# A change to a kernel

A Trainium2 kernel in raw Bass. Each change is traced through the code before it is run; then its result is given, and at the end why.

## The inputs

From the reference program:

~~~python
kernel_name = 'mk_xattn_ffn_d1_seqx_r4_ad2f57'
~~~

The reference program's inputs, by name, type and shape:

~~~text
x: float32 [4, 512, 512]
ctx_2048: float32 [4, 512, 512]
L0_xattn_Wq: float32 [512, 512]
L0_xattn_bq: float32 [512]
L0_xattn_Wkv: float32 [512, 1024]
L0_xattn_bkv: float32 [1024]
L0_xattn_Wp: float32 [512, 512]
L0_xattn_bp: float32 [512]
L0_ffn_router_w: float32 [32, 512]
L0_ffn_expert_bias: float32 [32]
L0_ffn_gate_w: float32 [32, 256, 512]
L0_ffn_up_w: float32 [32, 256, 512]
L0_ffn_down_w: float32 [32, 512, 256]
L0_ffn_shared_gate_w: float32 [256, 512]
L0_ffn_shared_up_w: float32 [256, 512]
L0_ffn_shared_down_w: float32 [512, 256]
~~~

## The kernel

This version passes the check below. Parts that the changes do not touch are left out, as marked.

~~~python
import math
from contextlib import ExitStack
import concourse.bass as bass
from concourse import mybir
F32 = mybir.dt.float32
BF16 = mybir.dt.bfloat16
F16 = mybir.dt.float16
I32 = mybir.dt.int32
U32 = mybir.dt.uint32
I8 = mybir.dt.int8
U8 = mybir.dt.uint8
U16 = mybir.dt.uint16
ACT = mybir.ActivationFunctionType
ALU = mybir.AluOpType
AX = mybir.AxisListType
P = 128
ROUND = 1.5 * 2.0 ** 23
def attention_and_experts(nc, x, ctx_in, wq, wkv, wp, biases, bv, router, ebias, moe_w, out):
    T, D = x.shape
    TK = ctx_in.shape[0]
    DC = D // P
    HD = 32
    H = D // HD
    TT = T // P
    KT = TK // P
    GK = KT // DC
    E = router.shape[1] // DC
    I = D // 2
    TOP = 4
    EW = moe_w.shape[2]
    HALF = TK // 2
    LAG = 7
    BEHIND = 3
    OUT_AT = (9, 10, 11, 13, 14)
    NS = 4
    SURE = T * TOP // P
    RT = SURE + E
    NT = RT + 8
    RING = 8
    FREE_RING = 5
    SHARED = TT
    LIST_AT = (9, 10, 11, 12)
    AHEAD = 2
    SHARED_PIECES = 4
    SHARED_AT = (5, 6, 7, 8)
    QSCALE = 1.0 / math.sqrt(HD)
    LN255 = math.log(255.0)
    EPS = 1e-5
    PAIR = 2 * H
    xn2_dram = nc.dram_tensor("xn2_dram", (T, D + E), F32, kind="Internal").ap()
    xn_dram = nc.dram_tensor("xn_dram", (T, D), F32, kind="Internal").ap()
    with ExitStack() as es:
        def sb(name, shape, dt):
            return es.enter_context(nc.sbuf_tensor(name, shape, dt))
        psS = [es.enter_context(nc.psum_tensor(f"psS{c}", [P, HALF], F32)) for c in range(2)]
        psAV = [es.enter_context(nc.psum_tensor(f"psAV{c}", [P, D], F32)) for c in range(2)]
        psT = es.enter_context(nc.psum_tensor("psT", [P, D], F32))
        psP = es.enter_context(nc.psum_tensor("psP", [P, D], F32))
        ident = sb("ident", [P, P], F32)
        identb = sb("identb", [P, P], BF16)
        ones3 = sb("ones3", [3, P], BF16)
        bias3 = sb("bias3", [3, 3 * D], BF16)
        logits = sb("logits", [P, TT, E], F32)
        neghalf = sb("neghalf", [P, 1], F32)
        upper = sb("upper", [P, P], BF16)
        onesb = sb("onesb", [P, P], BF16)
        ebias_sb = sb("ebias_sb", [P, E], F32)
        count = sb("count", [P, P], F32)
        count_i = sb("count_i", [P, P], I32)
        count_h = sb("count_h", [P, P], F16)
        part = sb("part", [P, 1], F32)
        part_i = sb("part_i", [P, 1], I32)
        own_rows = sb("own_rows", [P, SHARED], I32)
        WORDS = 50900
        mem = sb("mem", [P, WORDS], F32)
        at = [0]
        def cut(words, dt=F32):
            a = mem[:, at[0]:at[0] + words]
            at[0] += words
            assert at[0] <= WORDS, at[0]
            return a if dt == F32 else a.bitcast(dt)
        kT = cut(H * TK // 2, BF16).rearrange("p (h k) -> p h k", h=H)
        v = cut(KT * D // 2, BF16).rearrange("p (n d) -> p n d", n=KT)
        wq_sb = cut(DC * D).rearrange("p (c n) -> p c n", c=DC)
        wp_sb = cut(DC * D).rearrange("p (c n) -> p c n", c=DC)
        router_sb = cut(DC * E).rearrange("p (c e) -> p c e", c=DC)
        bvT = cut(DC)
        svm = cut(DC)
        vmax = cut(2 * DC)[:, 0:DC]
        sv = cut(DC)
        rv = cut(DC)
        xt = cut(D)
        xr = cut(D)
        xn = cut(D)
        xnT = cut(D).rearrange("p (c t) -> p c t", c=DC)
        qst = cut(H * P // 2, BF16).rearrange("p (h j d) -> p h j d", h=H, j=4)
        q8 = cut(D // 4, I8)
        bst = cut(6)
        mv = cut(2)
        ve = [cut(1) for _ in range(2)]
        rstd = [cut(1) for _ in range(2)]
        shift = [cut(4)[:, 0:1] for _ in range(2)]
        amax, rc, rz = cut(H), cut(H), cut(H)
        sq = [cut(H) for _ in range(2)]
        nsq = [cut(H) for _ in range(2)]
        Z = [cut(H) for _ in range(2)]
        x1_stats = cut(8)
        x1_sum, x1_squares, minus_mean = x1_stats[:, 0:1], x1_stats[:, 1:2], x1_stats[:, 2:3]
        M = cut(2 * NS)
        NB = cut(NS)
        phase_start = at[0]
        ct = [cut(D) for _ in range(4)]
        cT = cut(DC * 4 * P).rearrange("p (c t) -> p c t", c=DC)
        vTb = mem[:, phase_start:phase_start + DC * TK // 2].bitcast(BF16).rearrange("p (c t) -> p c t", c=DC)
        bias_at = H * TK // 2
        bias_sb = mem[0:1, bias_at:bias_at + 3 * D]
        bias_rows = mem[0:1, bias_at + 3 * D:bias_at + 3 * 3 * D].bitcast(BF16)[:, 0:9 * D].rearrange(
            "p (r n) -> p r n", r=3)
        vT = cut(DC * TK).rearrange("p (c t) -> p c t", c=DC)
        vT8 = cut(DC * TK // 4, I8).rearrange("p (c t) -> p c t", c=DC)
        qT0 = mem[:, at[0]:at[0] + H * P // 2].bitcast(BF16).rearrange("p (h q) -> p h q", h=H)
        ks = [cut(D) for _ in range(2)]
        behind_keys = at[0]
        k8 = cut(D // 4, I8)
        kr = cut(D)
        kamax, ksc, krc = cut(H), cut(H), cut(H)
        kst = [cut(H * P // 2, BF16).rearrange("p (h j d) -> p h j d", h=H, j=4) for _ in range(2)]
        wkv_sb = cut(DC * 2 * D).rearrange("p (c n) -> p c n", c=DC)
        x_buf = (xt, xr, cut(D), logits[:].rearrange("p t e -> p (t e)"))
        at[0] = phase_start
        pb = [cut(TK // 2, BF16).rearrange("p (j b q) -> p j b q", b=2, q=P) for _ in range(NS)]
        S = [cut(TK) for _ in range(NS)]
        an = cut(D)
        anT = cut(D).rearrange("p (c t) -> p c t", c=DC)
        x1 = cut(D)
        xn2 = cut(D)
        at[0] = behind_keys
        p8 = [cut(TK // 4, U8) for _ in range(NS)]
        pT = [cut(TK // 4, U16) for _ in range(NS)]
        xn2T = cut(D).rearrange("p (c t) -> p c t", c=DC)
        qT = [qT0, cut(H * P // 2, BF16).rearrange("p (h q) -> p h q", h=H)]
        at[0] = 0
        MU = 4
        shared_w = cut(EW)
        xg = [cut(D + E) for _ in range(MU)]
        xT = [cut(D).rearrange("p (c t) -> p c t", c=DC) for _ in range(2)]
        gu = [cut(2 * I) for _ in range(2)]
        sg = [cut(I) for _ in range(2)]
        hid = [cut(I) for _ in range(2)]
        hT = [cut(I).rearrange("p (c t) -> p c t", c=I // P) for _ in range(2)]
        y_all = cut(MU * D)
        y = [y_all[:, l * D:(l + 1) * D] for l in range(MU)]
        assert at[0] <= 12 * TK // 2
        absl, ex, u, lnu, inv, score, sel, full, prod, share = (
            cut(TT * E).rearrange("p (t e) -> p t e", t=TT) for _ in range(10))
        onehot = [cut(TT * E).rearrange("p (t e) -> p t e", t=TT) for _ in range(TOP)]
        maskb = cut(TT * E // 2, BF16)
        top8 = cut(TT * 8).rearrange("p (t k) -> p t k", t=TT)
        top8i = cut(TT * 8, U32).rearrange("p (t k) -> p t k", t=TT)
        topf = cut(TT * TOP).rearrange("p (t k) -> p t k", t=TT)
        slotf, slot_n = (cut(TOP * TT).rearrange("p (k t) -> p k t", k=TOP) for _ in range(2))
        slot_i = cut(TOP * TT // 2, F16).rearrange("p (k t) -> p k t", k=TOP)
        share_sum = cut(TT)
        tiles_of, ends, base, ones_e = cut(E), cut(E), cut(E), cut(E)
        ends_i = cut(E, I32)
        extraf = cut(1)
        extra_sb = cut(1, I32)
        ends_col = cut(1)
        passed_hot = cut(NT // 2, BF16)
        te_sb = cut(NT, I32)
        pad_of, token_id = cut(NT), cut(TT)
        rows_sb = cut(NT, I32)
        rows_by = rows_sb.rearrange("p (g l) -> p g l", l=MU)
        tile_rows = [cut(2, I32) for _ in range(MU)]
        kept = [cut(1) for _ in range(2)]
        assert at[0] <= (H * TK + KT * D) // 2
        ring = cut(RING * EW)
        lists = ring[:, FREE_RING * EW:RING * EW]
        place_words, named_words = TT * P // 2, TT * NT // 2
        place_hot = [lists[:, i * place_words:(i + 1) * place_words].bitcast(F16).rearrange("p (t i) -> p t i", t=TT)
                     for i in range(2)]
        lists = lists[:, 2 * place_words:]
        named = [lists[:, i * named_words:(i + 1) * named_words].bitcast(F16).rearrange("p (t n) -> p t n", t=TT)
                 for i in range(2)]
        assert 2 * place_words + 2 * named_words <= (RING - FREE_RING) * EW
        bankK = (psP[:], psAV[1][:], psAV[0][:], psS[0][:, D:2 * D])
        bankT = psT[:]
        def bank_of(k):
            return psAV[0][:] if isinstance(k, int) and k <= AHEAD else bankT
        bankH = psP[:, 0:I]
        bankG = (psS[0][:, 0:D], psS[0][:, D:2 * D])
        bankY = (psS[1][:, 0:D], psS[1][:, D:2 * D])
        bankR = psAV[0][:]
        bankX = psAV[1][:]
        bankL = psAV[0][:, 0:NT]
        def sem(name):
            return es.enter_context(nc.semaphore(name))
        attn_done = sem("attn_done")
        attn_ev = sem("attn_ev")
        attn_mm = sem("attn_mm")
        attn_tr = sem("attn_tr")
        av_done = sem("av_done")
        bias_in = sem("bias_in")
        bias_moved = sem("bias_moved")
        bias_part = sem("bias_part")
        key_bias_moved = sem("key_bias_moved")
        bias_ready = sem("bias_ready")
        bias_split = sem("bias_split")
        c_ev = sem("c_ev")
        c_tr = sem("c_tr")
        constants_ready = sem("constants_ready")
        down_mm = sem("down_mm")
        exp_done = sem("exp_done")
        gu_mm = sem("gu_mm")
        gu_ready = sem("gu_ready")
        hT_ready = sem("hT_ready")
        h_ready = sem("h_ready")
        h_tr = sem("h_tr")
        k_amax = sem("k_amax")
        k_high = sem("k_high")
        k_low = sem("k_low")
        k_mid = sem("k_mid")
        k_mm = sem("k_mm")
        k_ready = sem("k_ready")
        k_recip = sem("k_recip")
        k_rest = sem("k_rest")
        k_scale = sem("k_scale")
        k_whole = sem("k_whole")
        logits_cp = sem("logits_cp")
        passed = sem("passed")
        probs_ready = sem("probs_ready")
        q8_ready = sem("q8_ready")
        q_amax = sem("q_amax")
        spread_zero = sem("spread_zero")
        q_recip = sem("q_recip")
        q_scale = sem("q_scale")
        q_spread = sem("q_spread")
        query_ev = sem("query_ev")
        query_mm = sem("query_mm")
        query_tr = sem("query_tr")
        r_abs = sem("r_abs")
# ... lines 242 to 256 left out
        v8_ready = sem("v8_ready")
# ... lines 258 to 263 left out
        v_whole = sem("v_whole")
# ... lines 265 to 296 left out
        half_max = [sem(f"half_max_{i}") for i in range(2)]
        keys_moved = [sem(f"keys_moved_{i}") for i in range(2)]
        ln_ag = sem("ln_ag")
        ln_bn = sem("ln_bn")
        mean_ready = sem("mean_ready")
        x1_squared = sem("x1_squared")
        ln_root = [sem(f"ln_root_{i}") for i in range(2)]
        expert_in = [sem(f"expert_in_{i}") for i in range(RING)]
        added = sem("added")
        own_in = [sem(f"own_in_{i}") for i in range(MU)]
        probs_moved = [sem(f"probs_moved_{i}") for i in range(NS)]
        queries_moved = [sem(f"queries_moved_{i}") for i in range(2)]
        minus_ready = sem("minus_ready")
        scores_made = [sem(f"scores_made_{i}") for i in range(2)]
        tokens_in = [sem(f"tokens_in_{i}") for i in range(4)]
        y_stored = [sem(f"y_stored_{i}") for i in range(2)]
        def due(value):
            return not isinstance(value, int) or value > 0
        def apart(eng, value):
            if not isinstance(value, int):
                eng.sem_inc(passed, 1)
        def there(t):
            return not isinstance(t, int) or 0 <= t < TT
        def within(n):
            return not isinstance(n, int) or 0 <= n < TT * H
        block = es.enter_context(nc.Block())
        def bc(ap, n):
            return ap.unsqueeze(2).to_broadcast([P, ap.shape[1], n])
        def hv(ap):
            return ap.rearrange("p (h d) -> p h d", h=H)
        def query_bank(t):
            return psS[1][:, D:2 * D] if isinstance(t, int) and t == 0 else psP[:]
        def pe_query(pe, t, stage):
            if not there(t):
                return
            if stage == 0:
                pe.wait_ge(xn_in, 16 * (t + 1))
                if due(t - 3):
                    pe.wait_ge(router_ev, t - 3)
                if due(t):
                    pe.wait_ge(query_ev, t)
                if due(t - 2):
                    pe.wait_ge(attn_ev, t - 2)
                for c in range(DC):
                    last = nc.tensor.transpose(psT[:, c * P:(c + 1) * P], xn[:, c * P:(c + 1) * P], ident[:])
                last.then_inc(query_tr, 1)
            else:
                c = stage - 1
                if c == 0:
                    pe.wait_ge(query_ev, t + 1)
                    if due(t):
                        pe.wait_ge(q8_ready, t)
                    if due(t - 3):
                        pe.wait_ge(logits_cp, t - 3)
                    nc.tensor.matmul(query_bank(t), ones3[:], bias3[:, 0:D], start=True, stop=False)
                last = nc.tensor.matmul(query_bank(t), xnT[:, c, :], wq_sb[:, c, :], start=False, stop=(c == DC - 1))
                if c == DC - 1:
                    last.then_inc(query_mm, 1)
        def pe_finish(pe, t, stage, bank):
            if not there(t):
                return
            if stage == 0:
                pe.wait_ge(attn_done, t + 1)
                pe.wait_ge(query_ev, t + 3 if not isinstance(t, int) else min(t + 3, TT))
                for c in range(DC):
                    last = nc.tensor.transpose(psT[:, c * P:(c + 1) * P], an[:, c * P:(c + 1) * P], ident[:])
                last.then_inc(attn_tr, 1)
            elif stage == 1:
                pe.wait_ge(x_again, 16 * (t + 1))
                nc.tensor.matmul(bank[:], ident[:], xr, start=True, stop=False)
                nc.tensor.matmul(bank[:], ones3[:], bias3[:, 2 * D:3 * D], start=False, stop=False)
            else:
                c = stage - 2
                if c == 0:
                    pe.wait_ge(attn_ev, t + 1)
                last = nc.tensor.matmul(bank[:], anT[:, c, :], wp_sb[:, c, :], start=False, stop=(c == DC - 1))
                if c == DC - 1:
                    last.then_inc(attn_mm, 1)
        def pe_route(pe, t, stage):
            if not there(t):
                return
            if stage == 0:
                pe.wait_ge(xn2_ready, t + 1)
                pe.wait_ge(attn_ev, t + 2 if not isinstance(t, int) else min(t + 2, TT))
                for c in range(DC):
                    last = nc.tensor.transpose(psT[:, c * P:(c + 1) * P], xn2[:, c * P:(c + 1) * P], ident[:])
                last.then_inc(router_tr, 1)
            else:
                pe.wait_ge(router_ev, t + 1)
                pe.wait_ge(q8_ready, t + 4 if not isinstance(t, int) else min(t + 4, TT))
                for c in range(DC):
                    last = nc.tensor.matmul(psP[:, 0:E], xn2T[:, c, :], router_sb[:, c, :],
                                            start=(c == 0), stop=(c == DC - 1))
                last.then_inc(router_mm, 1)
        def pe_step(pe, tt, l):
            n, p, h = PAIR * tt + l, l // H, l % H
            t = 2 * tt + p
            def scores(c, m, pm, hm):
                if due(m):
                    pe.wait_ge(half_max[c], m)
                for k in range(HALF // D):
                    last = nc.tensor.matmul(psS[c][:, k * D:(k + 1) * D], qT[pm][:, hm, :],
                                            kT[:, hm, c * HALF + k * D:c * HALF + (k + 1) * D],
                                            start=True, stop=True)
                last.then_inc(scores_made[c], 1)
            if there(t):
                if h == 0:
                    pe.wait_ge(queries_moved[p], 16 * (tt + 1))
                scores(0, n, p, h)
            if not isinstance(n, int) or 0 <= n - LAG < TT * H:
                ho, slot, bank = (h - LAG) % H, (l - LAG) % NS, psAV[p if h >= LAG else 1 - p]
                if isinstance(n, int) and n == LAG:
                    pe.wait_ge(v_moved, 16 * DC)
                    pe.wait_ge(wp_scaled, DC)
                pe.wait_ge(probs_ready, n - LAG + 1)
                if ho == 0 and due(t - 1):
                    pe.wait_ge(x1_ready, t - 1)
                for b in range(KT):
                    last = nc.tensor.matmul(bank[:, ho * HD:(ho + 1) * HD], pb[slot][:, b // 2, b % 2, :],
                                            v[:, b, ho * HD:(ho + 1) * HD], start=(b == 0), stop=(b == KT - 1))
                last.then_inc(av_done, 1)
            if within(n - 1):
                if isinstance(n, int) and n == 1:
                    for b in range(2):
                        pe.wait_ge(keys_moved[b], 16 * KT // 2)
                scores(1, n - 1, p if h else 1 - p, (h - 1) % H)
            if h == 2:
                pe_query(pe, t + 1, 0)
            if 4 <= h < 4 + DC:
                pe_query(pe, t + 1, h - 3)
            if h == 8:
                pe_finish(pe, t - 1, 0, None)
            if h in OUT_AT:
                pe_finish(pe, t - 1, 1 + OUT_AT.index(h), psAV[1 - p])
            if h == 12:
                pe_route(pe, t - 2, 0)
            if h == 14:
                pe_route(pe, t - 2, 1)
        def act_step(act, tt, l):
            n, p, h = PAIR * tt + l, l // H, l % H
            t = 2 * tt + p
            if h == 11 and there(t - 2):
                if due(t - 1):
                    act.wait_ge(router_tr, t - 1)
                nc.scalar.activation(xn2T.rearrange("p c t -> p (c t)"), psT[:], ACT.Copy).then_inc(router_ev, 1)
            if h == 10 and there(t + 1):
                act.wait_ge(queries_moved[p], 16 * (tt + 1))
                act.wait_ge(q8_ready, t + 2)
                nc.scalar.activation(qst[:, :, 0:3, :], hv(q8).unsqueeze(2).to_broadcast([P, H, 3, HD]),
                                         ACT.Copy).then_inc(q_spread, 1)
            if h == 1 and there(t - 2):
                if due(t - 1):
                    act.wait_ge(mean_ready, t - 1)
                if due(t - 2):
                    act.wait_ge(xn2_stored, 16 * (t - 2))
                    act.wait_ge(router_tr, t - 2)
                nc.scalar.activation(xn2, x1, ACT.Square, bias=minus_mean, accum_out=x1_squares).then_inc(x1_squared, 1)
            if h == 15 and there(t - 2):
                if due(t - 1):
                    act.wait_ge(router_mm, t - 1)
                nc.scalar.activation(logits[:, t - 2, :] if isinstance(t, int)
                                         else logits[:, bass.ds(t - 2, 1), :].rearrange("p a e -> p (a e)"),
                                         psP[:, 0:E], ACT.Copy).then_inc(logits_cp, 1)
            if h == 0 and there(t + 1):
                act.wait_ge(query_tr, t + 2)
                nc.scalar.activation(xnT.rearrange("p c t -> p (c t)"), psT[:], ACT.Copy).then_inc(query_ev, 1)
            if h == 7 and there(t - 1):
                if due(t):
                    act.wait_ge(attn_tr, t)
                if due(t - 1):
                    act.wait_ge(attn_mm, t - 1)
                nc.scalar.activation(anT.rearrange("p c t -> p (c t)"), psT[:], ACT.Copy).then_inc(attn_ev, 1)
            if h == 13 and there(t - 1):
                if due(t):
                    act.wait_ge(attn_mm, t)
                if due(16 * (t - 1)):
                    act.wait_ge(x1_stored, 16 * (t - 1))
                if due(t - 1):
                    act.wait_ge(xn2_ready, t - 1)
                nc.scalar.activation(x1, psAV[1 - p][:], ACT.Copy, accum_out=x1_sum).then_inc(x1_ready, 1)
            if there(t):
                slot, use = l % NS, (PAIR // NS) * tt + l // NS
                act.wait_ge(bias_ready, n + 1)
                if due(16 * use):
                    act.wait_ge(probs_moved[slot], 16 * use)
                nc.scalar.activation(p8[slot], S[slot], ACT.Exp, bias=NB[:, slot:slot + 1],
                                         scale=sq[p][:, h:h + 1], accum_out=Z[p][:, h:h + 1]).then_inc(exp_done, 1)
        def dve_mean(dve, t):
            dve.wait_ge(ln_bn, t + 1)
            apart(dve, t + 1)
            if due(3 * t):
                dve.wait_ge(ln_root[0], 3 * t)
                apart(dve, t + 1)
            nc.vector.bn_aggr(mv, bst).then_inc(ln_ag, 1)
        def dve_stats(dve, t, b):
            dve.wait_ge(x_in, 16 * (t + 1))
            if due(t):
                dve.wait_ge(ln_ag, t)
            nc.vector.bn_stats(bst, x_buf[b]).then_inc(ln_bn, 1)
        def dve_scale(dve, t):
            if not there(t):
                return
            dve.wait_ge(query_mm, t + 1)
            nc.vector.tensor_reduce(amax, hv(query_bank(t)), AX.X, ALU.max, apply_absolute_value=True).then_inc(q_amax, 1)
        def dve_whole(dve, t, p):
            if not there(t):
                return
            dve.wait_ge(q_scale, t + 1)
            nc.vector.reciprocal(rc, sq[p]).then_inc(q_recip, 1)
            dve.wait_ge(q_recip, t + 1)
            if due(t):
                dve.wait_ge(q_spread, t)
            nc.vector.scalar_tensor_tensor(hv(q8), hv(query_bank(t)), QSCALE, bc(rc, HD), ALU.mult, ALU.mult).then_inc(q8_ready, 1)
        def dve_step(dve, tt, l):
            n, p, h = PAIR * tt + l, l // H, l % H
            t = 2 * tt + p
            slot, before = l % NS, (l - 1) % NS
            if there(t):
                dve.wait_ge(scores_made[0], n + 1)
                if due(n - NS + 1):
                    dve.wait_ge(exp_done, n - NS + 1)
                if isinstance(n, int) and n < DC:
                    dve.wait_ge(v8_ready, n + 1)
                nc.vector.tensor_scalar(S[slot][:, 0:HALF], psS[0][:], 1.0, None, ALU.mult, ALU.max,
                                            accum_out=M[:, 2 * slot:2 * slot + 1]).then_inc(half_max[0], 1)
            if h == LAG and there(t - 1):
                if due(H * t):
                    dve.wait_ge(av_done, H * t)
                nc.vector.reciprocal(rz, Z[1 - p]).then_inc(rz_ready, 1)
                if due(t):
                    dve.wait_ge(rz_ready, t)
                if due(t - 1):
                    dve.wait_ge(attn_tr, t - 1)
                nc.vector.tensor_tensor(hv(an), hv(psAV[1 - p][:]), bc(rz, HD), ALU.mult).then_inc(attn_done, 1)
            if h == 8:
                dve_scale(dve, t + 1)
            if within(n - 1):
                dve.wait_ge(scores_made[1], n)
                dve.wait_ge(half_max[0], n)
                nc.vector.tensor_scalar(S[before][:, HALF:TK], psS[1][:], 1.0, M[:, 2 * before:2 * before + 1],
                                            ALU.mult, ALU.max,
                                            accum_out=M[:, 2 * before + 1:2 * before + 2]).then_inc(half_max[1], 1)
            if h == 10:
                dve_whole(dve, t + 1, 1 - p)
        def pool_root(pool, k, t):
            if k == 0:
                pool.wait_ge(ln_ag, t + 1)
                apart(pool, t + 1)
                nc.gpsimd.tensor_scalar(ve[k], mv[:, 1:2], EPS, 1.0, ALU.add, ALU.mult).then_inc(ln_root[k], 1)
            else:
                pool.wait_ge(x1_squared, t + 1)
                apart(pool, t + 1)
                nc.gpsimd.tensor_scalar(ve[k], x1_squares, 1.0 / D, EPS, ALU.mult, ALU.add).then_inc(ln_root[k], 1)
            pool.wait_ge(ln_root[k], 3 * t + 1)
            apart(pool, t + 1)
            nc.gpsimd.tensor_tensor(rstd[k], ve[k], neghalf[:], ALU.pow).then_inc(ln_root[k], 1)
            pool.wait_ge(ln_root[k], 3 * t + 2)
            apart(pool, t + 1)
            if k == 0:
                nc.gpsimd.tensor_scalar(shift[k], mv[:, 0:1], rstd[k], -1.0, ALU.mult, ALU.mult).then_inc(ln_root[k], 1)
            else:
                nc.gpsimd.tensor_scalar(shift[k], minus_mean, rstd[k], 1.0, ALU.mult, ALU.mult).then_inc(ln_root[k], 1)
        def pool_normal(pool, t, b):
            pool.wait_ge(ln_root[0], 3 * t + 3)
            apart(pool, t + 1)
            nc.gpsimd.tensor_scalar(x_buf[b], x_buf[b], rstd[0], shift[0], ALU.mult, ALU.add).then_inc(xn_ready, 1)
        def pool_scale(pool, t, p):
            pool.wait_ge(q_amax, t + 1)
            apart(pool, t + 1)
            nc.gpsimd.tensor_scalar(sq[p], amax, QSCALE / 127.0, 1e-8, ALU.mult, ALU.max).then_inc(q_scale, 1)
            pool.wait_ge(q_scale, t + 1)
            apart(pool, t + 1)
            nc.gpsimd.tensor_scalar(nsq[p], sq[p], -1.0, 1.0, ALU.mult, ALU.mult).then_inc(minus_ready, 1)
        def pool_spread(pool, t):
            pool.wait_ge(q8_ready, t + 1)
            apart(pool, t + 1)
            nc.gpsimd.tensor_scalar(qst[:, :, 0:3, :], hv(q8).unsqueeze(2).to_broadcast([P, H, 3, HD]),
                                        1.0, 0.0, ALU.mult, ALU.add).then_inc(q_spread, 1)
        def pool_step(pool, tt, l):
            n, p, h = PAIR * tt + l, l // H, l % H
            t = 2 * tt + p
            if there(t):
                slot = l % NS
                if h == 0:
                    pool.wait_ge(minus_ready, t + 1)
                    apart(pool, t + 1)
                pool.wait_ge(half_max[1], n + 1)
                apart(pool, n + 1)
                if due(n - NS + 1):
                    pool.wait_ge(exp_done, n - NS + 1)
                    apart(pool, n - NS + 1)
                nc.gpsimd.tensor_scalar(NB[:, slot:slot + 1], M[:, 2 * slot + 1:2 * slot + 2],
                                            nsq[p][:, h:h + 1], LN255, ALU.mult, ALU.add).then_inc(bias_ready, 1)
                if isinstance(n, int) and n < DC // 2:
                    for c in (2 * n, 2 * n + 1):
                        nc.gpsimd.tensor_scalar(wp_sb[:, c, :], wp_sb[:, c, :], sv[:, c:c + 1], 1.0, ALU.mult,
                                                    ALU.mult).then_inc(wp_scaled, 1)
            if not isinstance(n, int) or 0 <= n - BEHIND < TT * H:
                m = n - BEHIND
                slot = (l - BEHIND) % NS
                use = (PAIR // NS) * tt + (l - BEHIND) // NS
                pool.wait_ge(probs_moved[slot], 16 * (use + 1))
                apart(pool, 16 * (use + 1))
                if due(m - NS + 1):
                    pool.wait_ge(av_done, m - NS + 1)
                    apart(pool, m - NS + 1)
                if isinstance(m, int) and m == 0:
                    pool.wait_ge(v_moved, 16 * DC)
                nc.gpsimd.tensor_scalar(
                    pb[slot], pT[slot].bitcast(U8).rearrange("p (j q b) -> p j b q", b=2, q=P),
                    1.0, 0.0, ALU.mult, ALU.add).then_inc(probs_ready, 1)
            if h == 15 and there(t - 1):
                if due(t):
                    pool.wait_ge(x1_ready, t)
                    apart(pool, t)
                nc.gpsimd.tensor_scalar(minus_mean, x1_sum, -1.0 / D, 1.0, ALU.mult, ALU.mult).then_inc(mean_ready, 1)
            if h == 2 and there(t - 2):
                pool_root(pool, 1, t - 2)
            if h == 3 and there(t - 2):
                if isinstance(t, int):
                    pool.wait_ge(ln_root[1], 3 * (t - 2) + 3)
                else:
                    pool.wait_ge(ln_root[1], 3 * t - 3)
                    apart(pool, t)
                if due(t - 2):
                    pool.wait_ge(xn2_stored, 16 * (t - 2))
                    apart(pool, t)
                    pool.wait_ge(router_tr, t - 2)
                    apart(pool, t)
                nc.gpsimd.tensor_scalar(xn2, x1, rstd[1], shift[1], ALU.mult, ALU.add).then_inc(xn2_ready, 1)
            if h == 7 and there(t + 1):
                pool_scale(pool, t + 1, 1 - p)
        def rows(ap, t):
            return ap[t * P:(t + 1) * P, :] if isinstance(t, int) else ap[bass.ds(t * P, P), :]
        def sp_ahead(sp, h):
            if h in SHARED_AT:
                piece = SHARED_AT.index(h)
                done = (TT - 1) * H + -(-(piece + 1) * (EW // SHARED_PIECES) // (TK // 2))
                words = slice(piece * EW // SHARED_PIECES, (piece + 1) * EW // SHARED_PIECES)
                for c in range(2):
                    sp.wait_ge(scores_made[c], done)
                sp.dma_start(shared_w[:, words], moe_w[E, :, words]).then_inc(shared_in, 16)
            if h == 9:
                for c in range(2):
                    sp.wait_ge(scores_made[c], (TT - 1) * H + 6)
                for k in range(MU):
                    sp.wait_ge(xn2_stored, 16 * (k + 1))
                    sp.dma_start(xg[k][:, 0:D], rows(xn2_dram, k)[:, 0:D]).then_inc(own_in[k], 16)
        def sp_step(sp, tt, l):
            n, p, h = PAIR * tt + l, l // H, l % H
            t = 2 * tt + p
            if h == 3 and there(t + 2):
                sp.wait_ge(query_tr, t + 2)
                apart(sp, t + 2)
                sp.dma_start(xn, rows(xn_dram, t + 2)).then_inc(xn_in, 16)
            if h == 2 and there(t - 1):
                if due(t - 1):
                    sp.wait_ge(attn_mm, t - 1)
                    apart(sp, t - 1)
                sp.dma_start(xr, rows(x, t - 1)).then_inc(x_again, 16)
            if h == 5 and there(t - 2):
                if due(t - 1):
                    sp.wait_ge(xn2_ready, t - 1)
                    apart(sp, t - 1)
                sp.dma_start(rows(xn2_dram, t - 2)[:, 0:D], xn2).then_inc(xn2_stored, 16)
            if h == 10 and there(t + 1):
                sp.wait_ge(q_spread, t + 2)
                apart(sp, t + 2)
                if due(H * t):
                    sp.wait_ge(scores_made[1], H * t)
                    apart(sp, H * t)
                sp.dma_start_transpose(qT[1 - p], qst.rearrange("p h j d -> p (h j d)")).then_inc(queries_moved[1 - p], 16)
            if there(t):
                slot, use = l % NS, (PAIR // NS) * tt + l // NS
                sp.wait_ge(exp_done, n + 1)
                apart(sp, n + 1)
                if due(n - NS + 1):
                    sp.wait_ge(probs_ready, n - NS + 1)
                    apart(sp, n - NS + 1)
                sp.dma_start_transpose(pT[slot].rearrange("p (j q) -> p j q", q=P),
                                           p8[slot].bitcast(U16)).then_inc(probs_moved[slot], 16)
                if isinstance(t, int) and t == TT - 1:
                    sp_ahead(sp, h)
            if h == 15 and there(t - 1):
                if due(t):
                    sp.wait_ge(x1_ready, t)
                    apart(sp, t)
                sp.dma_start(rows(out, t - 1), x1).then_inc(x1_stored, 16)
        def keyed(ap):
            return ap.rearrange("p (j q b) -> p j b q", b=2, q=P)
        def by_parity(ap):
            return ap.rearrange("p (j b q) -> p j b q", b=2, q=P)
        def pairs(eng, step):
            for l in range(PAIR):
                step(eng, 0, l)
            with eng.Fori(1, TT // 2 - 1) as tt:
                for l in range(PAIR):
                    step(eng, tt, l)
            for l in range(PAIR):
                step(eng, TT // 2 - 1, l)
        def pool_constants(pool):
            nc.gpsimd.memset(onesb[:], 1.0).then_inc(r_iota, 1)
            pool.wait_ge(r_iota, 1)
            nc.gpsimd.affine_select(out=upper[:], in_=onesb[:], compare_op=ALU.is_gt, fill=0.0, base=0,
                                        pattern=[[1, P]], channel_multiplier=-1).then_inc(r_iota, 1)
            nc.gpsimd.iota(count_i[:], pattern=[[1, P]], base=0, channel_multiplier=0).then_inc(r_iota, 1)
            nc.gpsimd.iota(part_i[:], pattern=[[0, 1]], base=1, channel_multiplier=1).then_inc(r_iota, 1)
            nc.gpsimd.iota(own_rows[:], pattern=[[P, SHARED]], base=0, channel_multiplier=1).then_inc(r_iota, 1)
            pool.wait_ge(r_iota, 5)
            nc.gpsimd.tensor_copy(count[:], count_i[:]).then_inc(r_iota, 1)
            nc.gpsimd.tensor_copy(part[:], part_i[:]).then_inc(r_iota, 1)
            pool.wait_ge(r_iota, 7)
            nc.gpsimd.tensor_copy(count_h[:], count[:]).then_inc(r_iota, 1)
        def pe_tokens(pe, k, l):
            pe.wait_ge(own_in[l], 16 * (k // MU + 1))
            if due(k):
                pe.wait_ge(xT_ready, k)
            if k == 0:
                pe.wait_ge(x1_ready, TT - 1)
            if k == AHEAD + 1:
# ... lines 717 to 732 left out
        def pe_up(pe, k, o, w, seen=None, xo=None):
            pe.wait_ge(xT_ready, (k if seen is None else seen) + 1)
            if due(k - 1):
                pe.wait_ge(gu_ready, k - 1)
            for c in range(DC):
                last = nc.tensor.matmul(bankG[o], xT[o if xo is None else xo][:, c, :], w(c * 2 * I, 2 * I), start=(c == 0), stop=(c == DC - 1))
            last.then_inc(gu_mm, 1)
        def pe_down(pe, k, o, w):
            pe.wait_ge(hT_ready, k + 1)
            if due(k - 1):
                pe.wait_ge(y_ready, k - 1)
            for c in range(I // P):
                last = nc.tensor.matmul(bankY[o], hT[o][:, c, :], w(DC * 2 * I + c * D, D),
                                        start=(c == 0), stop=(c == I // P - 1))
            last.then_inc(down_mm, 1)
        def act_tokens(act, k, o):
            act.wait_ge(tokens_tr, k + 1)
            if due(k - 1):
                act.wait_ge(gu_mm, k - 1)
            nc.scalar.activation(xT[o].rearrange("p c t -> p (c t)"), bank_of(k), ACT.Copy).then_inc(xT_ready, 1)
        def act_hidden(act, k, o):
            act.wait_ge(h_tr, k + 1)
            if due(k - 1):
                act.wait_ge(down_mm, k - 1)
            nc.scalar.activation(hT[o].rearrange("p c t -> p (c t)"), bankH, ACT.Copy).then_inc(hT_ready, 1)
        def act_silu(act, k, o):
            act.wait_ge(gu_ready, k + 1)
            if due(k - 1):
                act.wait_ge(h_ready, k - 1)
            nc.scalar.activation(sg[o], gu[o][:, 0:I], ACT.Silu).then_inc(silu_ready, 1)
        def dve_gate(dve, k, o):
            dve.wait_ge(gu_mm, k + 1)
            if due(k - 1):
                dve.wait_ge(silu_ready, k - 1)
            nc.vector.tensor_scalar(gu[o], bankG[o], 7.0, -7.0, ALU.min, ALU.max).then_inc(gu_ready, 1)
        def dve_hid(dve, k, o):
            dve.wait_ge(silu_ready, k + 1)
            if due(k - 1):
                dve.wait_ge(h_tr, k - 1)
            nc.vector.tensor_tensor(hid[o], sg[o], gu[o][:, I:2 * I], ALU.mult).then_inc(h_ready, 1)
        def shared_weights(at0, n):
            return shared_w[:, at0:at0 + n]
# ... lines 775 to 821 left out
        def pe_ends(pe):
            pe.wait_ge(r_ends, 1)
            nc.tensor.transpose(bankX[0:E, E:E + P], ends, ident[:]).then_inc(r_totals, 1)
        def pe_experts(pe):
            pe.wait_ge(r_ends, 2)
            nc.tensor.matmul(bankX[:, E + P:E + P + NT], onesb[0:E, :], passed_hot[0:E, :],
                             start=True, stop=True).then_inc(r_totals, 1)
        def pe_list(pe, j):
            pe.wait_ge(list_made, 3 * j + 3)
            for t in range(TT):
                last = nc.tensor.matmul(bankL, place_hot[j % 2][:, t, :], named[j % 2][:, t, :],
                                        start=(j == 0 and t == 0), stop=(j == TOP - 1 and t == TT - 1))
            last.then_inc(listed, 1)
        def act_early_out(act, k):
            o = k % 2
            act.wait_ge(down_mm, k + 1)
            if k >= 2:
                act.wait_ge(y_stored[o], 16 * (k // 2))
            nc.scalar.activation(y[o], bankY[o], ACT.Copy).then_inc(y_ready, 1)
        def act_early(act):
# ... lines 842 to 852 left out
            act.wait_ge(logits_cp, TT)
            act.wait_ge(av_done, TT * H)
            nc.scalar.activation(absl, logits[:], ACT.Abs).then_inc(r_abs, 1)
            act.wait_ge(r_abs, 1)
# ... lines 857 to 873 left out
        def dve_early(dve):
            done = [0]
            def then(instruction):
                done[0] += 1
                instruction.then_inc(r_chain, 1)
                if due(done[0]):
                    dve.wait_ge(r_chain, done[0])
            v_ = nc.vector
            def gate(k):
                dve_gate(dve, k, k % 2)
            def hidden(k):
                dve_hid(dve, k, k % 2)
            def tokens(k):
                dve.wait_ge(tokens_tr, k + 1)
                nc.vector.tensor_copy(xT[k].rearrange("p c t -> p (c t)"), bank_of(k)).then_inc(xT_ready, 1)
# ... lines 889 to 896 left out
            hidden(1)
            dve.wait_ge(av_done, TT * H)
            dve.wait_ge(router_mm, TT)
            dve.wait_ge(logits_cp, TT)
# ... lines 901 to 971 left out
            def name_of(j, half):
                if j >= 2:
                    dve.wait_ge(listed, j - 1)
                for t in range(half * TT // 2, (half + 1) * TT // 2):
                    last = v_.tensor_scalar(named[j % 2][:, t, :], count[:, 0:NT], slot_n[:, j, t:t + 1],
                                            token_id[:, t:t + 1], ALU.is_equal, ALU.mult)
                last.then_inc(list_made, 1)
            def place_of(j):
                if j >= 2:
                    dve.wait_ge(listed, j - 1)
                v_.tensor_tensor(place_hot[j % 2], places, slot_i[:, j, :].unsqueeze(2).to_broadcast([P, TT, P]),
                                 ALU.is_equal).then_inc(list_made, 1)
# ... lines 984 to 1013 left out
        def load_expert(sp, e, s, piece):
            words = slice(piece * EW // 2, (piece + 1) * EW // 2)
            sp.dma_start(ring[:, s * EW + words.start:s * EW + words.stop], moe_w[e, :, words]).then_inc(expert_in[s], 16)
        def sp_early(sp):
            def tokens(k):
                sp.dma_start(xg[k % MU][:, 0:D], rows(xn2_dram, k)[:, 0:D]).then_inc(own_in[k % MU], 16)
# ... lines 1020 to 1026 left out
            sp.wait_ge(xn2_stored, 16 * TT)
            sp.wait_ge(av_done, TT * H)
            sp.wait_ge(router_mm, TT)
            sp.wait_ge(logits_cp, TT)
# ... lines 1031 to 1066 left out
        def sp_end(sp):
            extra = sp.value_load(extra_sb[0:1, 0:1], min_val=0, max_val=E // 2)
            end = extra * 2 + (SHARED + SURE)
            sp.wait_ge(added, 16 * (extra * 2 + SURE))
            apart(sp, end)
        FIRST = SHARED // MU
        GROUPS = SURE // MU
        def column(ap, k):
            return ap[:, k:k + 1] if isinstance(k, int) else ap[:, bass.ds(k, 1)]
        def later(kk, l):
            return not isinstance(kk, int) or MU * kk + l > SHARED
# ... lines 1078 to 1091 left out
        def pool_gather(pool, l, list_column):
            nc.gpsimd.indirect_dma_start(out=xg[l], out_offset=None, in_=xn2_dram,
                                         in_offset=bass.IndirectOffsetOnAxis(list_column, 0),
                                         bounds_check=T - 1, oob_is_err=False).then_inc(tokens_in[l], 16)
        def pool_add(pool, out_rows, values, landed):
            nc.gpsimd.indirect_dma_start(out=out, out_offset=bass.IndirectOffsetOnAxis(out_rows, 0),
                                         in_=values, in_offset=None, compute_op=ALU.add,
                                         bounds_check=T - 1, oob_is_err=False).then_inc(landed, 16)
        def pool_gather_next(pool, kk, l):
            k = MU * kk + l
            pool.wait_ge(tile_rows_ready, k - SHARED + 1)
            apart(pool, k)
            pool.wait_ge(share_kept, k - SHARED + 1)
            apart(pool, k)
            pool_gather(pool, l, tile_rows[l][:, 1:2])
# ... lines 1107 to 1117 left out
        def pool_tail(pool, end):
            pool.wait_ge(added, 16 * (end - SHARED))
            apart(pool, end)
            for l in range(MU):
                pool.wait_ge(tokens_in[l], 16 * ((end - SHARED + 5 + MU - 1 - l) // MU))
                apart(pool, end)
        def pool_early(pool):
            def add(k):
                pool.wait_ge(y_ready, k + 1)
                pool.wait_ge(x1_stored, 16 * (k + 1))
                pool_add(pool, own_rows[:, k:k + 1], y[k % 2], y_stored[k % 2])
# ... lines 1129 to 1136 left out
        def pool_first(pool):
            pool.wait_ge(rows_ready, 1)
            pool.wait_ge(share_stored, 16)
            for l in range(MU):
                pool.wait_ge(tokens_tr, SHARED - MU + l + 1)
                pool_gather(pool, l, rows_sb[:, l:l + 1])
        def pool_routed(pool):
            for o in range(2):
                pool.wait_ge(y_stored[o], 16 * SHARED // 2)
            routed(pool, pool_step_routed, pool_tail)
        def expert_of(eng, k):
            return eng.value_load(column(te_sb[0:1, :], k - SHARED), min_val=0, max_val=E - 1)
        def weights_of(e):
            return lambda at0, n: ring[:, bass.ds((e % RING) * EW + at0, n)]
        def pe_gathered(pe, kk, l):
            pe.wait_ge(tokens_in[l], 16 * (kk - FIRST + 1))
            pe.wait_ge(xT_ready, MU * kk + l)
            for c in range(DC):
                last = nc.tensor.transpose(bankT[:, c * P:(c + 1) * P], xg[l][:, c * P:(c + 1) * P], ident[:])
            last.then_inc(tokens_tr, 1)
        def pe_routed(pe, kk, l):
# ... lines 1158 to 1161 left out
            if later(kk, l):
                w_before = weights_of(expert_of(pe, k - 1))
            else:
                pe_gathered(pe, kk, l)
            pe_gathered(pe, kk + (l + 1) // MU, (l + 1) % MU)
# ... lines 1167 to 1172 left out
        def pe_end(pe, end):
            last_weights = weights_of(expert_of(pe, end - 1))
            pe_hidden(pe, end - 1, 1)
            pe_down(pe, end - 1, 1, last_weights)
        def act_routed(act, kk, l):
            k, o, b = MU * kk + l, l % 2, (l - 1) % 2
            if not later(kk, l):
                act_tokens(act, k, o)
            act_tokens(act, k + 1, b)
            if later(kk, l):
                act_hidden(act, k - 1, b)
            act_silu(act, k, o)
        def act_end(act, end):
            act_hidden(act, end - 1, 1)
        def dve_routed_out(dve, k, l, to=None):
            o = l % 2
            dve.wait_ge(down_mm, k + 1)
            if not isinstance(k, int):
                dve.wait_ge(added, 16 * (k - SHARED - 2))
            elif l < 2:
                dve.wait_ge(y_stored[o], 16 * SHARED // 2)
            nc.vector.tensor_scalar(y[l] if to is None else to, bankY[o], kept[o], None, ALU.mult).then_inc(y_ready, 1)
        def dve_tile_rows(dve, kk, l):
            k = MU * kk + l
            if isinstance(k, int):
                group = rows_by[:, kk - FIRST:kk - FIRST + 2, l]
            else:
                group = rows_by[:, bass.ds(kk - FIRST, 2), l]
                dve.wait_ge(added, 16 * (k - SHARED - 3))
            nc.vector.tensor_copy(tile_rows[l], group).then_inc(tile_rows_ready, 1)
# ... lines 1203 to 1217 left out
        def dve_end(dve, end):
            dve.wait_ge(share_kept, end - SHARED)
            dve_routed_out(dve, end - 1, 1, y_all[:, bass.ds(((end - 1) % MU) * D, D)])
            dve.wait_ge(added, 16 * (end - SHARED - 3))
            dve.sem_inc(share_kept, 1)
            dve.sem_inc(tile_rows_ready, 1)
        @block.sync
        def _(sp):
# ... lines 1226 to 1234 left out
            def load_context(g, r):
                i = 4 * g + r
                sp.wait_ge(c_tr, i + 1)
                apart(sp, i + 1)
                nxt = ctx_in[bass.ds((i + 4) * P, P), :] if not isinstance(i, int) else rows(ctx_in, i + 4)
                sp.dma_start(ct[r], nxt).then_inc(context_in[r], 16)
            def move_biases(j, moved):
                for r in range(3):
                    sp.dma_start(bias3[r:r + 1, j * D:(j + 1) * D], bias_rows[:, r, j * D:(j + 1) * D]).then_inc(moved, 16)
# ... lines 1244 to 1254 left out
            def store_normal(t, b):
                sp.wait_ge(xn_ready, t + 1)
                apart(sp, t + 1)
                if due(t):
                    sp.wait_ge(xn_stored, 16 * t)
                    apart(sp, t)
                sp.dma_start(rows(xn_dram, t), x_buf[b]).then_inc(xn_stored, 16)
# ... lines 1262 to 1270 left out
            def move_keys(g, r):
                i = 4 * g + r
                sp.wait_ge(k_low, i + 1)
                apart(sp, i + 1)
                dst = kT[:, :, bass.ds(i * P, P)] if not isinstance(i, int) else kT[:, :, i * P:(i + 1) * P]
                sp.dma_start_transpose(dst, kst[r % 2].rearrange("p h j d -> p (h j d)")).then_inc(keys_moved[r % 2], 16)
            def keys(g, prefetch):
                for r in range(4):
                    if prefetch:
                        load_context(g + 1, r)
                    if r >= 1:
                        move_keys(g, r - 1)
                move_keys(g, 3)
# ... lines 1284 to 1323 left out
            def normal(t, b):
                pool_root(pool, 0, t)
                pool_normal(pool, t, b)
# ... lines 1327 to 1347 left out
        def _(act):
            def context(g, r):
                i = 4 * g + r
                act.wait_ge(c_tr, i + 1)
                if due(i - 3):
                    act.wait_ge(k_mm, i - 3)
                nc.scalar.activation(cT[:, :, r * P:(r + 1) * P],
                                         psT[:].rearrange("p (c t) -> p c t", c=DC), ACT.Copy).then_inc(c_ev, 1)
            def evacuate_values(g):
                for m in range(DC):
                    act.wait_ge(v_mm, 4 * g + m + 1)
                    if m == 0:
                        act.wait_ge(w_kv, 32)
                    dst = vT[:, m, bass.ds(g * D, D)] if not isinstance(g, int) else vT[:, m, g * D:(g + 1) * D]
                    nc.scalar.activation(dst, psS[m % 2][:, 0:D], ACT.Identity, bias=bvT[:, m:m + 1]).then_inc(v_ev, 1)
            def high(g, r):
                i = 4 * g + r
                act.wait_ge(k_ready, i + 1)
                if due(16 * (2 * g + r // 2)):
                    act.wait_ge(keys_moved[r % 2], 16 * (2 * g + r // 2))
                act.wait_ge(constants_ready, 5)
                nc.scalar.activation(kst[r % 2][:, :, 0, :], hv(ks[r % 2]), ACT.Copy).then_inc(k_high, 1)
            def middle(g, r):
                act.wait_ge(k_rest, 4 * g + r + 1)
                nc.scalar.activation(kst[r % 2][:, :, 1, :], hv(kr), ACT.Copy).then_inc(k_mid, 1)
            def whole_values(m):
                act.wait_ge(v_recip, m + 1)
                nc.scalar.activation(vT8[:, m, :], vT[:, m, :], ACT.Identity, scale=rv[:, m:m + 1]).then_inc(v8_ready, 1)
            def keys(g, first=False, last=False):
                evacuate_values(g)
                for r in range(4):
                    if not last:
                        context(g + 1, r)
                    else:
                        whole_values(r)
                    if r >= 1:
# ... lines 1384 to 1399 left out
        def _(dve):
            def rest(g, r):
                dve.wait_ge(k_high, 4 * g + r + 1)
                if due(4 * g + r):
                    dve.wait_ge(k_low, 4 * g + r)
                nc.vector.tensor_tensor(hv(kr), hv(ks[r % 2]), kst[r % 2][:, :, 0, :], ALU.subtract).then_inc(k_rest, 1)
            def low(g, r):
                dve.wait_ge(k_mid, 4 * g + r + 1)
                nc.vector.tensor_tensor(kst[r % 2][:, :, 2, :], hv(kr), kst[r % 2][:, :, 1, :],
                                            ALU.subtract).then_inc(k_low, 1)
            def keys(g):
                last = isinstance(g, int) and g == GK - 1
                first = isinstance(g, int) and g == 0
                for m in range(DC):
                    dve.wait_ge(v_ev, 4 * g + m + 1)
                    part = vT[:, m, bass.ds(g * D, D)] if not isinstance(g, int) else vT[:, m, g * D:(g + 1) * D]
                    nc.vector.tensor_reduce((svm if first else vmax)[:, m:m + 1], part, AX.X, ALU.max,
                                                apply_absolute_value=True).then_inc(v_amax, 1)
                    if last:
# ... lines 1419 to 1445 left out
            def values(m):
                col = slice(m, m + 1)
                dve.wait_ge(v_amax, KT + m - DC + 1)
                nc.vector.tensor_tensor(svm[:, col], svm[:, col], vmax[:, col], ALU.max).then_inc(v_top, 1)
                dve.wait_ge(v_top, GK - 2 + m + 1)
                nc.vector.tensor_scalar(sv[:, col], svm[:, col], 1.0 / 127.0, 1e-8, ALU.mult, ALU.max).then_inc(v_scale, 1)
                dve.wait_ge(v_scale, m + 1)
                nc.vector.reciprocal(rv[:, col], sv[:, col]).then_inc(v_recip, 1)
            dve.wait_ge(bias_in, 16)
            parts = 0
            for j in (1, 0, 2):
                whole = bias_sb[:, j * D:(j + 1) * D]
                for r in range(3):
                    part = bias_rows[:, r, j * D:(j + 1) * D]
                    nc.vector.tensor_copy(part, whole).then_inc(bias_split if r == 2 else bias_part, 1)
                    if r < 2:
                        parts += 1
# ... lines 1463 to 1478 left out
            def transpose_context(g, r):
                i = 4 * g + r
                pe.wait_ge(context_in[r], 16 * (g + 1))
                if due(i):
                    pe.wait_ge(c_ev, i)
                for c in range(DC):
                    last = nc.tensor.transpose(psT[:, c * P:(c + 1) * P], ct[r][:, c * P:(c + 1) * P], ident[:])
                last.then_inc(c_tr, 1)
# ... lines 1487 to 1533 left out
def _chunks(a):
    import numpy as np
    return np.ascontiguousarray(a.reshape(-1, P, a.shape[-1]).transpose(1, 0, 2).reshape(P, -1))
def kernel(**inputs):
# ... lines 1538 to 1542 left out
    D = x.shape[-1]
    def expert(gate, up, down):
        return np.concatenate([_chunks(np.concatenate([gate.T, up.T], axis=1)), _chunks(down.T)], axis=1)
# ... lines 1546 to 1562 left out
    for name, array in arrays.items():
        array = np.ascontiguousarray(array)
        fed[f"in_{name}"] = array
        aps[name] = nc.dram_tensor(f"in_{name}", array.shape, mybir.dt.from_np(array.dtype), kind="ExternalInput").ap()
    out = nc.dram_tensor("out_y", (x.size // D, D), F32, kind="ExternalOutput").ap()
# ... lines 1568 to 1571 left out
~~~

## The check

Each version is built for the chip and then run in the instruction-level simulator with its race detector on. The run must end, and the outputs must be finite and agree with the reference within bounds. A version can fail by a data race, a semaphore race, a deadlock, NaN or inf, wrong values, a read of memory that it has not written, or a refusal by the build. The simulator fills memory that was never written with NaN and refuses most reads of bytes that still belong to an earlier tile.

## Change 1, to the kernel above

~~~diff
--- before.py
+++ after.py
@@ -29,10 +29,11 @@
     TOP = 4
     EW = moe_w.shape[2]
     HALF = TK // 2
-    LAG = 7
+    LAG = 6
     BEHIND = 3
     OUT_AT = (9, 10, 11, 13, 14)
     NS = 4
+    WIDE = 2
     SURE = T * TOP // P
     RT = SURE + E
     NT = RT + 8
@@ -128,7 +129,8 @@
         wkv_sb = cut(DC * 2 * D).rearrange("p (c n) -> p c n", c=DC)
         x_buf = (xt, xr, cut(D), logits[:].rearrange("p t e -> p (t e)"))
         at[0] = phase_start
-        pb = [cut(TK // 2, BF16).rearrange("p (j b q) -> p j b q", b=2, q=P) for _ in range(NS)]
+        pb = [cut(TK // 2, BF16).rearrange("p (j b q) -> p j b q", b=2, q=P) for _ in range(WIDE)]
+        at[0] += (NS - WIDE) * TK // 2
         S = [cut(TK) for _ in range(NS)]
         an = cut(D)
         anT = cut(D).rearrange("p (c t) -> p c t", c=DC)
@@ -404,7 +406,7 @@
                     pe.wait_ge(queries_moved[p], 16 * (tt + 1))
                 scores(0, n, p, h)
             if not isinstance(n, int) or 0 <= n - LAG < TT * H:
-                ho, slot, bank = (h - LAG) % H, (l - LAG) % NS, psAV[p if h >= LAG else 1 - p]
+                ho, slot, bank = (h - LAG) % H, (l - LAG) % WIDE, psAV[p if h >= LAG else 1 - p]
                 if isinstance(n, int) and n == LAG:
                     pe.wait_ge(v_moved, 16 * DC)
                     pe.wait_ge(wp_scaled, DC)
@@ -597,13 +599,13 @@
                 use = (PAIR // NS) * tt + (l - BEHIND) // NS
                 pool.wait_ge(probs_moved[slot], 16 * (use + 1))
                 apart(pool, 16 * (use + 1))
-                if due(m - NS + 1):
-                    pool.wait_ge(av_done, m - NS + 1)
-                    apart(pool, m - NS + 1)
+                if due(m - WIDE + 1):
+                    pool.wait_ge(av_done, m - WIDE + 1)
+                    apart(pool, m - WIDE + 1)
                 if isinstance(m, int) and m == 0:
                     pool.wait_ge(v_moved, 16 * DC)
                 nc.gpsimd.tensor_scalar(
-                    pb[slot], pT[slot].bitcast(U8).rearrange("p (j q b) -> p j b q", b=2, q=P),
+                    pb[slot % WIDE], pT[slot].bitcast(U8).rearrange("p (j q b) -> p j b q", b=2, q=P),
                     1.0, 0.0, ALU.mult, ALU.add).then_inc(probs_ready, 1)
             if h == 15 and there(t - 1):
                 if due(t):
~~~

### Trace

**Step 1. The hunks in order.**
- Constants: `LAG` goes from 7 to 6, and `WIDE = 2` is new. `LAG` sets the PE step of each attention-value product, the `psAV` choice, the `n == LAG` wait and the DVE step `h == LAG`.
- `pb`: two buffers are cut instead of four, then `at[0] += (NS - WIDE) * TK // 2`.
- `pe_step`: the `pb` index becomes `(l - LAG) % WIDE`.
- `pool_step`: the `av_done` wait becomes `m - WIDE + 1`, and the output becomes `pb[slot % WIDE]`. `pT[slot]` keeps four slots.

Heads per token tile and sizes: `bankK` slices `psS[0][:, D:2*D]` from a `HALF`-wide tensor and `psAV` is one bank, which fits D = 512, H = 16, DC = 4, PAIR = 32, HALF = 1024, TK = 2048.

**Step 2. Layout.** Does `S` move? Before, four cuts of TK/2 took 2·TK words. Now two cuts take TK and the skip adds (4-2)·TK//2 = TK. `S`, `an`, `x1` and `xn2` keep their addresses, and the two live buffers are the former `pb[0]` and `pb[1]`. They alias `ct`/`vTb` as before. The first write, at m = 0, follows `pool.wait_ge(v_moved, 16 * DC)`; later Pool writes come after that wait. No size grows.

**Step 3. Do writer and reader name the same buffer?** Pool uses `((l - 3) % 4) % 2`, the parity of m = n-3. PE uses `(l - 6) % 2`, the parity of n-6. PAIR = 32 is even, so the parity of l is that of n, inside `Fori` too. Product 0: Pool l = 3 gives slot 3-3 = 0, PE l = 6 gives 0. Product 5: Pool l = 8 gives 5%4%2 = 1, PE l = 11 gives 1. Across a pair boundary, at l = 0: Pool gives (-3)%4 = 1, then 1; product 32tt-3 is odd. PE l = 3 of that pair gives (-3)%2 = 1. They agree.

**Step 4. Can Pool overwrite a buffer being read?** The previous user of the buffer for m is product m-2. Pool waits for `av_done` ≥ m-1, which means products 0..m-2 have finished. `av_done` sits on the last matmul of each product, and the Trainium skill's TensorE page says matmuls complete in program order, so the count covers all KT matmuls. For m = 0 and 1, `due` is false and both buffers are fresh. For m = 2 the wait is ≥ 1. In the loop the value is symbolic and stays the same expression. The read is ordered behind the write by `pe.wait_ge(probs_ready, n - LAG + 1)`: product m waits for m+1. Both directions are closed.

**Step 5. Does the tighter wait close a cycle?** Pool step n needs `av_done` ≥ n-4, so product n-5, issued at PE step n+1. But the same Pool step already waited for `half_max[1]` ≥ n+1 for its bias. That comes from DVE step n+1 after `scores_made[1]` ≥ n+1, which PE issues in step n+1 after product n-5. The new wait is implied whenever a bias is computed.
PE step n+1 itself needs `probs_ready` ≥ n-4, from Pool step n-2, which needs product n-7 from PE step n-1. Each round from Pool through PE back to Pool goes back two steps.

**Step 6. The shorter lag with SP and ACT.** PE step n needs pb(n-6), hence SP's transpose of n-6 and exp n-6.
- SP step n waits for `probs_ready` ≥ n-3, product index n-4, from Pool step n-1. That needs DVE step n and PE step n, which need only transpose n-6. No cycle.
- ACT at h = 0 waits for `query_tr` from PE h = 2, which needs pb(-4) relative. ACT has issued exp through -1.
- ACT at h = 7 waits for `attn_tr` from PE h = 8, which needs pb(2); exp through 6 is issued. Pool step 5 makes pb(2) after bias 5, needing DVE step 6.
- ACT at h = 13 waits for `attn_mm` from PE h = 14, which needs pb(8), with exp through 12 issued.
- SP at h = 10 waits for `q_spread` from ACT step 10 and so DVE step 10; that needs PE step 10 and pb(4), and transposes through 9 are issued.

Each of these has slack.

**Step 7. DVE at `h == LAG`.** It now runs at h = 6 and waits for `av_done` ≥ H·t. The last product of t-1 is issued at PE n = H·t-1+6, which is h = 5. Does PE h = 5 need something from DVE step 6? Its scores need `half_max[0]` through index 4 and `half_max[1]` through index 3, both from steps up to 4. It closes. `an` is guarded by `attn_tr, t - 1`, and `Z[1 - p]` is complete through exp, transpose, Pool and product. ACT rewrites that parity only in tile t+1, behind later DVE maxima.

**Step 8. `psAV` banks.** At h = 6, `ho` = 0, and PE starts `psAV[p]` after `x1_ready` ≥ t-1, the evacuation of tile t-2, the bank's previous use. DVE meanwhile reads `psAV[1 - p]`, a different bank. PE writes `psAV[1 - p]` again at h = 9, after the h = 8 wait `attn_done, t + 1`. For h < 6, `p if h >= LAG else 1 - p` selects the old tile's bank. At n = 6 PE first writes `psAV[0]`, formerly in `bankK`. PE step 1 waited for all `keys_moved`, whose transposes follow the split of every key block, so those reads are finished.

**Step 9. The `n == LAG` waits.** They move to n = 6. `wp_scaled` reaches 4 in Pool steps 0 and 1. `v_moved` is already required by Pool step 3, before the pb(0) that PE step 6 needs. `v` is therefore in place before its first read.

**Step 10. The tail.** The last pb, m = 16·TT-1, is made at Pool n = 16·TT+2 and now waits for product 16·TT-3, from PE n = 16·TT+3. That product needs pb(16·TT-3) from Pool n = 16·TT, two steps earlier. No bias is left to imply this wait, so it must stand alone, and it does as far as the step functions go. The last product is at PE n = 16·TT+5, and DVE divides at h = 6. How pe_early, act_early, dve_early, pool_early and sp_early place the drain steps among the expert work is partly left out. The printed waits there use totals such as `av_done, TT * H`, which do not depend on the lag.
`pe_tokens` at k = 0 waits for `x1_ready, TT - 1`, which frees `psAV[0]`; tile TT-1 uses `psAV[1]`. It stays valid.

**Step 11. Operands and values.** Pool still reads and writes SBUF only, with the same shapes and dtypes. Each product still sums the same KT blocks in the same order, so the arithmetic is unchanged.

**Step 12. Forecast.** No fault follows from the printed lines. The riskiest access is Pool's rewrite of `pb[slot % WIDE]` two products later, closed by `pool.wait_ge(av_done, m - WIDE + 1)`. The remaining doubt is the partly omitted drain interleaving. The version is expected to pass.

Verdict before the run: it passes the check (chance of passing: 88 in 100).

### Result

The version passed the check. It also gave the right result on a Trainium2 chip.

## Why change 1 passed

A near version failed with a data race:

~~~text
RaceCondition: Single-core race (core 0)
WRITE(mem) without proper synchronization with prior op WRITE(mem) which is Pool instruction #91, but this WRITE is only synchronized with Pool instructions through #88.
Prior Instruction I-1554 :  PL TensorScalarPtr wait:S[k_mm]>=16 out=[dt.bfloat16@mem_set+60320:[[101800, 128], [1, 2048]]] in=[dt.int8@mem_set+165696:[[203600, 128], [256, 8], [1, 2], [2, 128]], 1, 0] op0=AluOpType.mult reverse0=False op1=AluOpType.add reverse1=False apply_transpose=False is_tensor_scalar_addr=False is_scalar_tensor_tensor=False is_tensor_tensor_scan=False negate_second_output=False  update:S[v_whole]++1
[cut]
~~~

From that version to this one:

~~~diff
--- before.py
+++ after.py
@@ -131,4 +131,5 @@
         at[0] = phase_start
         pb = [cut(TK // 2, BF16).rearrange("p (j b q) -> p j b q", b=2, q=P) for _ in range(WIDE)]
+        at[0] += (NS - WIDE) * TK // 2
         S = [cut(TK) for _ in range(NS)]
         an = cut(D)
~~~

The change could most easily have broken at the skip after the two `pb` cuts.

With TK = 2048, DC = 4 and D = 512, `ct` and `cT` take 4096 words, exactly the span of `vTb`. Two `pb` cuts take 2048 words. `at[0] += (NS - WIDE) * TK // 2` adds the other 2048, so `S` still starts where `vTb` ends, and `S[n]` lies on `vT[:, n, :]`. The early DVE waits fit only that placement: `dve.wait_ge(v8_ready, n + 1)` for `n < DC` covers the last read of that `vT` column.

The near version lacks the skip. Its message names a Pool write that increments `v_whole`, 2048 bf16 elements at element offset 60320, which is byte 120640. With `phase_start` at byte 112448, that is the third column of `vTb`, and also where `S[0]` would start after two 4096-byte `pb` buffers. The other write is cut off. It is likely DVE's first `S[slot][:, 0:HALF]`, the same 4096 bytes, whose printed waits name `scores_made[0]` and `v8_ready`, not `v_whole`.

The deciding rule comes from the code and the message: an aliased buffer is safe only at an address where the earlier accesses to its bytes are ordered before its first write, here by its waits. The reuse of `pb` itself is held by `pool.wait_ge(av_done, m - WIDE + 1)`.

The trace in hindsight. Step 2 decided it: `S`, `an`, `x1` and `xn2` keep their addresses, with 4 × 1024 = 2 × 1024 + 2048 words. It did not say which wait depends on that address. Steps 3 to 5 close the reuse of two buffers.

Step 6 is false where it says DVE step n and PE step n "need only transpose n-6". DVE step n also waits for `exp_done` at n - 3, so for exponentials through index n-4. These are earlier work, so no cycle follows.

Step 10 rested partly on left-out lines in the drain; the passing run settles that doubt for the simulator, and the correct result on the chip agrees.

To carry over. When a change removes some of several buffers cut from one arena, recompute the start of every later cut and check that each still overlays the bytes its first-write waits cover.
